# A change to a kernel

A Trainium2 kernel in raw Bass. Each change is traced through the code before it is run; then its result is given, and at the end why.

## The inputs

From the reference program:

~~~python
kernel_name = 'mk_seq_postln_d1_jaxref_r8_635b28'
~~~

The reference program's inputs, by name, type and shape:

~~~text
L0_attn_hidden_states: float32 [4, 256, 512]
L0_attn_in_proj_w: float32 [18560, 512]
L0_attn_conv_w: float32 [10240, 1, 4]
L0_attn_conv_b: float32 [10240]
L0_attn_dt_bias: float32 [128]
L0_attn_A_log: float32 [128]
L0_attn_D: float32 [128]
L0_attn_norm_w: float32 [8192]
L0_attn_out_proj_w: float32 [512, 8192]
L0_ffn_gate_wq: int32 [1376, 512]
L0_ffn_gate_scale: float32 [1376]
L0_ffn_up_wq: int32 [1376, 512]
L0_ffn_up_scale: float32 [1376]
L0_ffn_down_wq: int32 [512, 1376]
L0_ffn_down_scale: float32 [512]
~~~

## The kernel

This version passes the check below. Parts that the changes do not touch are left out, as marked.

~~~python
from contextlib import ExitStack
import numpy as np
import concourse.bass as bass
from concourse import mybir
P = 128
F32, F32R, I32 = mybir.dt.float32, mybir.dt.float32r, mybir.dt.int32
ALU = mybir.AluOpType
ACT = mybir.ActivationFunctionType
AX = mybir.AxisListType
BATCH, L, HID = 4, 256, 512
TOK = BATCH * L
NH, HD, NG, NST = 128, 64, 8, 128
# ... lines 13 to 15 left out
KC = HID // P
TT = TOK // P
NBLK = DIN // P
GB = NBLK // NG
HALF = TOK // 2
SC = L + P
FFN = 1376
FB = -(-FFN // P)
LATE = 8
# ... lines 25 to 29 left out
def build(nc, hid_t, hid_n, dt_pack, bc_pack, in_pack, out_pack, gu_pack, down_pack, ffn_scale,
# ... lines 31 to 33 left out
    with ExitStack() as ctx:
        def sb(name, shape, dt=F32):
            return ctx.enter_context(nc.sbuf_tensor(name, shape, dt))
        def sem(name):
            return ctx.enter_context(nc.semaphore(name))
        x_hi = sb("x_hi", [P, KC, TOK])
        x_lo = sb("x_lo", [P, KC, TOK])
# ... lines 41 to 43 left out
        wo_raw = sb("wo_raw", [P, 2, 514])
# ... lines 45 to 53 left out
        dt_relu, dt_e, dt_l, dt_t = (work[:, (3 + i) * TOK:(4 + i) * TOK] for i in range(4))
        yt_hi = sb("yt_hi", [P, 2, 4, P])
        yt_lo = sb("yt_lo", [P, 2, 4, P])
        acc = sb("acc", [P, TT, HID])
        x_raw = acc[:, :, :].rearrange("p a b -> p (a b)").rearrange("p (k t) -> p k t", k=KC)
# ... lines 59 to 62 left out
        xc = sb("xc", [P, 2, HALF])
# ... lines 64 to 66 left out
        dsc = sq[:, 0:HID // P, :].rearrange("p a b -> p (a b)")
# ... lines 68 to 70 left out
        ident = sb("ident", [P, P])
        ones = sb("ones", [P, 4])
        dtp = sb("dtp", [P, 2])
# ... lines 74 to 80 left out
        std_inv = sb("std_inv", [P, TT])
        fsc = sb("fsc", [P, 2, FB])
        ip = ctx.enter_context(nc.psum_tensor("ip", [P, 2, 512], F32))
        tr = ctx.enter_context(nc.psum_tensor("tr", [P, 2, 512], F32))
        df = ctx.enter_context(nc.psum_tensor("df", [P, 2, 512], F32))
# ... lines 86 to 91 stand in the diff
        g_stored = [sem("g_stored_even"), sem("g_stored_odd")]
        cum_stored, out_stored = sem("cum_stored"), sem("out_stored")
        pool_const, stair_done, x_hi_done, x_lo_done = sem("pool_const"), sem("stair_done"), sem("x_hi_done"), sem("x_lo_done")
        w_hi_done, w_lo_done, prm_done = sem("w_hi_done"), sem("w_lo_done"), sem("prm_done")
        wo_scaled = sem("wo_scaled")
        wo_hi_done, wo_lo_done = sem("wo_hi_done"), sem("wo_lo_done")
        ip_done, ip_free = sem("ip_done"), sem("ip_free")
        dt_pool = sem("dt_pool")
        dt_act, dt_dve, dt_ready = sem("dt_act"), sem("dt_dve"), sem("dt_ready")
        tap0_done, conv_done, tanh_done, silu_done = sem("tap0_done"), sem("conv_done"), sem("tanh_done"), sem("silu_done")
        gtanh_done = sem("gtanh_done")
        g_mm, g_evac, g_masked = sem("g_mm"), sem("g_evac"), sem("g_masked")
        tr_done, tr_free = sem("tr_done"), sem("tr_free")
        exp_done, m_done, diag_done = sem("exp_done"), sem("m_done"), sem("diag_done")
        y_free, y_mul = sem("y_free"), sem("y_mul")
        yhi_done, ylo_done, yt_used = sem("yhi_done"), sem("ylo_done"), sem("yt_used")
        sq_done, red_done, ss_done, ms_done, inv_done = (sem(n) for n in ("sq_done", "red_done", "ss_done", "ms_done", "inv_done"))
        out_done, out_free = sem("out_done"), sem("out_free")
        stat_done, aggr_done, normed = sem("stat_done"), sem("aggr_done"), sem("normed")
        ln_var, ln_inv = sem("ln_var"), sem("ln_inv")
        fsc_done, dsc_in = sem("fsc_done"), sem("dsc_in")
# ... lines 113 to 120 stand in the diff
        def group_loop(engine):
            return nc.Fori(0, NG - 1, engines=bass.OrderedEngineSet([engine.engine]), hint_back_edge=True)
        def r(ap):
            return ap.bitcast(F32R)
        def bc_bank(j):
            return (ip if j < 2 else yp)[:, j % 2, :]
        def bc_act(par):
            return x_act if par else g_act
        def chunk_tile(c):
            return c // 2, 4 * (c % 2)
# ... lines 131 to 140 stand in the diff
            def raw_free(s):
                sp.wait_ge(w_lo_done, s - 1)
                sp.wait_ge(prm_done, s - 1)
            def load_bc(s, par):
                raw_free(s)
                sp.dma_start(w_raw[:, par, :], bc_pack[s - 1]).then_inc(raw_in[par], 16)
            def load_in(k, par):
                raw_free(k + 9)
                sp.dma_start(w_raw[:, par, 0:1029], in_pack[k]).then_inc(raw_in[par], 16)
            def store_g(g, par):
# ... lines 151 to 157 stand in the diff
                for par in range(2):
                    load_bc(pair * 2 + par, par)
                    store_g(pair * 2 + (par - 4), par)
            load_bc(8, 0)
            store_g(4, 0)
# ... lines 163 to 166 left out
            sp.dma_start(g_sb[:, :, :], g_scratch[0]).then_inc(g_in, 16)
            def load_out(k, par):
                sp.wait_ge(y_free, k * 2)
                sp.wait_ge(wo_lo_done, k * 2)
                sp.dma_start(wo_raw[:, par, :], out_pack[k]).then_inc(wo_in[par], 16)
            def load_cum(k, q):
                rows = cum_scratch.rearrange("q (k h) (b t) -> k q (h b) t", h=2, b=2)[k, q]
                to_rows = cum_i[:, q, :, :, :].rearrange("p h b c -> p (h b) c")
                for p in range(0, P, STAIR):
                    for to, of in ((p, p), (L + p, P + p)):
                        n = L - of
                        sp.dma_start(to_rows[p:p + STAIR, :, to:to + n],
                                     rows[:, of:L].unsqueeze(0).broadcast_to([STAIR, 4, n])).then_inc(cum_in[q], 16)
            sp.dma_start(wo_raw[:, 0, :], out_pack[0]).then_inc(wo_in[0], 16)
            sp.wait_ge(dt_dve, 11)
            sp.dma_start(cum_scratch.rearrange("q h t -> h q t"),
                         dt_e[:, :].rearrange("h (q t) -> h q t", q=2)).then_inc(cum_stored, 16)
# ... lines 184 to 188 left out
            for par in range(2):
                sp.wait_ge(g_stored[par], 16 * NG // 2)
# ... lines 191 to 198 left out
            with group_loop(sp) as g:
# ... lines 200 to 203 left out
                sp.dma_start(g_sb[:, :, :], g_scratch[g + 1]).then_inc(g_in, 16)
# ... lines 205 to 208 left out
            def load_gu(n, par):
                if isinstance(n, int) and n < 2:
# ... lines 211 to 213 left out
                sp.dma_start(w_raw[:, par, 0:1024].bitcast(I32), gu_pack[n]).then_inc(f_raw_in[par], 16)
            def load_down(n, par):
                if isinstance(n, int) and n == 0:
                    sp.wait_ge(wo_lo_done, 2 + 2 * NBLK)
                    sp.wait_ge(y_free, 2 + 2 * NBLK)
                    sp.wait_ge(wo_hi_done, NBLK)
                elif isinstance(n, int) and n == 1:
                    pass
                else:
                    sp.wait_ge(fd_lo, n - 1)
# ... lines 224 to 229 stand in the diff
                for par in range(2):
                    load_gu(pair * 2 + par, par)
                    load_down(pair * 2 + par, par)
# ... lines 233 to 240 stand in the diff
            with sp.Fori(0, TT) as t:
                store_out(t)
            sp.wait_ge(out_stored, 16 * TT)
        @block.gpsimd
        def _(pool):
# ... lines 246 to 248 left out
            def split_lo(s, par, cols, taps):
                if taps:
                    pool.wait_ge(ip_free, (s - 1) * 4 - 2)
                pool.wait_ge(w_hi_done, s + 1)
                pool.tensor_tensor(r(w_lo[:, par, 0:cols]), w_raw[:, par, 0:cols], w_hi[:, par, 0:cols],
                                   ALU.subtract).then_inc(w_lo_done, 1)
                if taps:
                    pool.tensor_scalar(prm[:, par, 0:taps], w_raw[:, par, 1024:1024 + taps], 0.5, None,
                                       ALU.mult).then_inc(prm_done, 1)
# ... lines 258 to 262 left out
            def mask_g(g, par):
                m = mask[:, :].rearrange("p (a c) -> p a c", a=3)
                for b in range(BATCH):
                    pool.wait_ge(g_evac, g * 4 + (b + 3))
                    o = g_stage[:, par, b, :].rearrange("p (a c) -> p a c", a=3)
                    pool.tensor_tensor(o, o, m, ALU.mult).then_inc(g_masked, 1)
            pool.wait_ge(w_hi_done, 1)
            pool.tensor_tensor(r(w_lo[:, 0, 0:HID]), w_raw[:, 0, 0:HID], w_hi[:, 0, 0:HID],
                               ALU.subtract).then_inc(w_lo_done, 1)
            pool.sem_inc(prm_done, 1)
            pool.sem_inc(wo_lo_done, 2)
            pool.sem_inc(y_mul, FIRST)
            pool.wait_ge(w_hi_done, 2)
            pool.tensor_tensor(r(w_lo[:, 1, :]), w_raw[:, 1, 0:1024], w_hi[:, 1, :], ALU.subtract).then_inc(w_lo_done, 1)
# ... lines 277 to 296 stand in the diff
            split_lo(10, 0, 1024, 5)
            mask_g(7, 1)
            def inverse_roots(g, final=False):
                for t in range(TT):
                    pool.wait_ge(ms_done, g * TT + (t + 2))
# ... lines 302 to 305 left out
            def gated(k, q, par, kk, g):
                o = slice(q * HALF, (q + 1) * HALF)
# ... lines 308 to 310 left out
                pool.tensor_tensor(y_sb[:, bass.ds(kk, 1), o], x_act[:, par, o].unsqueeze(1),
                                   g_act[:, par, o].unsqueeze(1), ALU.mult).then_inc(y_mul, 1)
            def one(k, par, kk, g, ahead=True):
                pool.wait_ge(wo_hi_done, k + 1)
                pool.tensor_tensor(r(wo_lo[:, bass.ds(kk, 1), :]), wo_raw[:, par, 0:HID].unsqueeze(1),
                                   wo_hi[:, bass.ds(kk, 1), :], ALU.subtract).then_inc(wo_lo_done, 2)
# ... lines 317 to 320 left out
            for par in range(2):
                pool.wait_ge(g_stored[par], 16 * NG // 2)
            with group_loop(pool) as g:
                with pool.Fori(0, GB // 2) as pair:
# ... lines 325 to 327 left out
            with pool.Fori(0, GB // 2 - 1) as pair:
                for par in range(2):
                    one(pair * 2 + ((NG - 1) * GB + par), par, pair * 2 + par, NG - 1)
            for par in range(2):
                one(NBLK - 2 + par, par, GB - 2 + par, NG - 1, ahead=False)
            inverse_roots(NG - 1, final=True)
            for n in range(TT, 2 * TT):
                inverse_std(n)
        @block.scalar
        def _(act):
            act.sem_inc(g_evac, 2)
# ... lines 339 to 354 stand in the diff
                act.activation(dt_e[:, q * HALF:(q + 1) * HALF], ip[:, q, :], ACT.Abs,
                               bias=dtp[:, 0:1]).then_inc(dt_act, 1)
            act.wait_ge(dt_act, 3)
            act.activation(dt_e[:, :], dt_e[:, :], ACT.Exp, scale=-1.0).then_inc(dt_act, 1)
            def tap0(seq, c, bank, buf, col, par):
                act.wait_ge(ip_done, seq + 1)
                act.wait_ge(silu_done, c + 1)
                act.activation(xc[:, buf, :], bank, ACT.Identity, bias=prm[:, par, col + 4:col + 5],
                               scale=prm[:, par, col + 3:col + 4]).then_inc(tap0_done, 1)
            def tanh(seq, buf, dst):
                act.wait_ge(ip_free, seq + 1)
                act.activation(dst, xc[:, buf, :], ACT.Tanh).then_inc(tanh_done, 1)
            def stage_g(g, par, b, first=False):
                act.wait_ge(g_mm, g * 4 + (b + 1))
                if b == 0 and not first:
                    act.wait_ge(g_stored[par], (g - par) * 8)
                act.copy(g_stage[:, par, b, :], df[:, b % 2, 0:SC]).then_inc(g_evac, 1)
            def conv_bc(s, par, stage=0):
                for j in range(1, 5):
                    if stage and 2 <= j < 4:
                        stage_g(s - 2, par, j - 2, first=(stage == 1))
                    if j < 4:
                        tap0(s * 4 + (j - 2), s * 4 + (j - 4), bc_bank(j), j % 2, 5 * (j // 2), par)
                    else:
                        act.wait_ge(prm_done, s + 2)
                        tap0(s * 4 + 2, s * 4, bc_bank(0), 0, 0, 1 - par)
                    i = j - 1
                    tanh(s * 4 + (i - 2), i % 2, bc_act(par)[:, i // 2, (i % 2) * HALF:(i % 2 + 1) * HALF])
                split_hi(s + 2, par)
                if stage:
                    stage_g(s - 2, par, 2)
                    stage_g(s - 2, par, 3)
# ... lines 387 to 390 left out
            act.wait_ge(dt_act, 4)
            act.activation(dt_l[:, :], dt_e[:, :], ACT.Ln, bias=ones[:, 0:1]).then_inc(dt_act, 1)
# ... lines 393 to 429 left out
            def one(k, par, kk, g, ahead=2, last=False):
# ... lines 431 to 441 left out
                act.copy(r(wo_hi[:, bass.ds(kk, 1), :]), wo_raw[:, par, 0:HID].unsqueeze(1)).then_inc(wo_hi_done, 1)
# ... lines 443 to 461 left out
            def burst(g, final=False):
                def square(t):
                    act.wait_ge(red_done, g * TT + (t + 1))
# ... lines 465 to 476 left out
            def gu_hi(n, par):
# ... lines 478 to 482 left out
                act.copy(r(w_hi[:, par, :]), w_raw[:, par, 0:1024].bitcast(I32)).then_inc(f_hi, 1)
            def turned_hi(t):
                act.wait_ge(xt_done, t + 1)
                act.copy(r(x_hi[:, :, t * P:(t + 1) * P]),
                         tr[:, t % 2, :].rearrange("p (k t) -> p k t", k=KC)).then_inc(xt_hi, 1)
            act.wait_ge(g_evac, 2 + NG * BATCH)
            act.wait_ge(tr_free, 4)
            act.wait_ge(stair_done, 6)
            with group_loop(act) as g:
                with act.Fori(0, GB // 2 - 1) as pair:
# ... lines 493 to 495 left out
                one(g * GB + (GB - 1), 1, GB - 1, g, last=True)
                burst(g)
            with act.Fori(0, GB // 2 - 1) as pair:
                for par in range(2):
                    one(pair * 2 + ((NG - 1) * GB + par), par, pair * 2 + par, NG - 1)
            one(NBLK - 2, 0, GB - 2, NG - 1, ahead=1)
# ... lines 502 to 509 stand in the diff
                act.copy(xc[:, 0, :], ip[:, 0, :]).then_inc(fg_evac, 1)
            turned_hi(TT - 2)
            gate_out(0, 0)
            turned_hi(TT - 1)
            act.wait_ge(out_done, NG * TT + 1)
# ... lines 515 to 517 left out
            with act.Fori(1, LATE // 2) as pair:
# ... lines 519 to 529 left out
            def h_split(t, c, par):
                nb = min(4, FB - 4 * c)
                if c == 1 and not (isinstance(t, int) and t == 0):
                    act.wait_ge(fo_done, t)
                elif c == 2 or not (isinstance(t, int) and t == 0):
                    act.wait_ge(h_used, t * 2 + c // 2)
                act.copy(r(yt_hi[:, par, 0:nb, :]), h_sb[:, 4 * c:4 * c + nb, bass.ts(t, P)]).then_inc(h_hi, 1)
            act.wait_ge(fh_done, 2 * LATE + 1)
            h_split(0, 0, 0)
            h_split(0, 1, 1)
            act.wait_ge(fu_done, 2 * FB - 1)
# ... lines 541 to 543 left out
            act.wait_ge(fh_done, 2 * FB + 1)
            h_split(0, 2, 0)
            down_hi(LATE + 2, 0, late_down(LATE + 2)[0])
            for c in range(3):
                h_split(1, c, (1 + c) % 2)
            with act.Fori(1, TT // 2) as pair:
# ... lines 550 to 552 left out
        def _(dve):
            dve.sem_inc(silu_done, 2)
            dve.sem_inc(m_done, 2)
            dve.sem_inc(y_free, 2)
            dve.sem_inc(out_free, 2)
            dve.sem_inc(ylo_done, FIRST)
# ... lines 559 to 571 stand in the diff
                dve.tensor_scalar(dt_relu[:, q * HALF:(q + 1) * HALF], ip[:, q, :], dtp[:, 0:1], 0.0,
                                  ALU.add, ALU.max).then_inc(ip_free, 1)
            def tap(c, s, bank, buf, col, par):
                o = xc[:, buf, :].rearrange("p (b t) -> p b t", b=2)
                i = bank.rearrange("p (b t) -> p b t", b=2)
# ... lines 577 to 580 left out
                dve.scalar_tensor_tensor(o[:, :, s:], i[:, :, :L - s], prm[:, par, col + 3 - s:col + 4 - s],
                                         o[:, :, s:], ALU.mult,
                                         ALU.add).then_inc(conv_done if s < TAPS - 1 else ip_free, 1)
            def silu(c, buf, dst):
                dve.wait_ge(tanh_done, c + 1)
# ... lines 586 to 598 stand in the diff
                        silu(s * 4 + (i - 4), i % 2, bc_act(par)[:, i // 2, (i % 2) * HALF:(i % 2 + 1) * HALF])
                    elif not first:
# ... lines 601 to 617 stand in the diff
            dve.wait_ge(pool_const, 2)
            for b in range(BATCH):
                dve.tensor_tensor_scan(dt_e[:, b * L:(b + 1) * L], scan_ones, dt_t[:, b * L:(b + 1) * L], 0.0,
                                       ALU.mult, ALU.add).then_inc(dt_dve, 1)
            conv_bc(8, 0)
            def x_tap(k, q, s, par):
                tap(k * 2 + (32 + q), s, ip[:, q, :], q, 0, 1 - par)
            def x_silu(k, q, par):
                silu(k * 2 + (32 + q), q, x_act[:, par, q * HALF:(q + 1) * HALF])
            def gate(k, q, par):
                dve.wait_ge(gtanh_done, k * 2 + (q + 1))
                o = g_act[:, par, q * HALF:(q + 1) * HALF]
                dve.scalar_tensor_tensor(o, o, 1.0, ip[:, q, :], ALU.add, ALU.mult).then_inc(ip_free, 1)
            def x_times_dt(k, q, par):
                dve.wait_ge(tr_done, k * 2 + (5 + q))
                o = xs[:, par, 4 * q:4 * q + 4, :].rearrange("p t (h d) -> p t h d", h=2)
                i = tr[:, q, :].rearrange("p (t h d) -> p t h d", t=4, h=2)
                d = dt_tok[:, 4 * q:4 * q + 4, bass.ds(k * 2, 2)].unsqueeze(3).broadcast_to([P, 4, 2, HD])
                dve.tensor_tensor(o, i, d, ALU.mult).then_inc(tr_free, 1)
            for q in range(2):
                dve.wait_ge(tr_done, q + 1)
                dve.tensor_copy(dt_tok[:, 4 * q:4 * q + 4, :],
                                tr[:, q, :].rearrange("p (t h) -> p t h", t=4)).then_inc(tr_free, 1)
            x_tap(0, 0, 1, 0)
# ... lines 642 to 661 stand in the diff
                    dve.wait_ge(diag_done, k * 4 + (b + 1))
                dve.wait_ge(exp_done, k * 8 + (u + 1))
                dve.scalar_tensor_tensor(m_sb[:, u % 4, :], df[:, u % 2, 0:SC], 1.0, g_sb[:, b, :],
                                         ALU.min, ALU.mult).then_inc(m_done, 1)
            def y_skip(k, q, par):
                x = x_act[:, par, q * HALF:(q + 1) * HALF]
                dve.wait_ge(diag_done, k * 4 + (2 * q + 4))
                dve.scalar_tensor_tensor(x, x, wo_raw[:, par, HID + 1:HID + 2], yp[:, q, :],
                                         ALU.mult, ALU.add).then_inc(y_free, 1)
            def one(k, par, g, ahead=True, last=False):
                nxt = 1 - par
                dve.wait_ge(g_in, g * 16 + 16)
# ... lines 674 to 702 left out
            def burst(g, final=False):
                def rest(c):
                    t, b0 = chunk_tile(c)
                    dve.wait_ge(yhi_done, g * (2 * TT) + (c + 1))
                    dve.tensor_tensor(r(yt_lo[:, c % 2, :, :]), y_sb[:, b0:b0 + 4, t * P:(t + 1) * P],
                                      yt_hi[:, c % 2, :, :], ALU.subtract).then_inc(ylo_done, 1)
                def sum_squares(t):
                    dve.wait_ge(sq_done, g * TT + (t + 1))
                    dve.wait_ge(ss_done, g * TT + (t + 1))
                    dve.tensor_reduce(red[:, :], sq[:, :, :].rearrange("p k t -> p t k"), AX.X,
                                      ALU.add).then_inc(red_done, 1)
# ... lines 714 to 724 left out
                for t in range(TT):
                    dve.wait_ge(ss_done, g * TT + (t + 2))
                    dve.tensor_scalar(ms[:, t:t + 1], yp[:, 0, SS + t:SS + t + 1], 1.0 / (GB * P), 4 * EPS,
                                      ALU.mult, ALU.add).then_inc(ms_done, 1)
# ... lines 729 to 733 left out
                    dve.scalar_tensor_tensor(acc[:, t, :], ip[:, t % 2, :], inv[:, t:t + 1], acc[:, t, :],
                                             ALU.mult, ALU.add).then_inc(out_free, 1)
                    if t + 1 < TT:
                        rest(2 * t + 3)
                    if final:
                        dve.wait_ge(out_free, (NG - 1) * TT + (t + 3))
# ... lines 740 to 743 left out
            def moments(n):
                t = n % TT
                dve.bn_stats(stats[:, t, :], acc[:, t, :]).then_inc(stat_done, 1)
# ... lines 747 to 749 left out
                dve.tensor_scalar(var[:, t:t + 1], mv[:, t, 1:2], EPS, None, ALU.add).then_inc(ln_var, 1)
            def normalize(n):
                t = n % TT
                dve.wait_ge(ln_inv, n + 1)
                dve.tensor_scalar(acc[:, t, :], acc[:, t, :], mv[:, t, 0:1], std_inv[:, t:t + 1], ALU.subtract,
                                  ALU.mult).then_inc(normed, 1)
            def turned_lo(t):
                dve.wait_ge(xt_hi, t + 1)
                o = slice(t * P, (t + 1) * P)
                dve.tensor_tensor(r(x_lo[:, :, o]), tr[:, t % 2, :].rearrange("p (k t) -> p k t", k=KC),
                                  x_hi[:, :, o], ALU.subtract).then_inc(xt_lo, 1)
            def gu_lo(n, par):
                dve.wait_ge(f_hi, n + 1)
                dve.tensor_tensor(r(w_lo[:, par, :]), w_raw[:, par, 0:1024].bitcast(I32), w_hi[:, par, :],
                                  ALU.subtract).then_inc(f_lo, 1)
            dve.wait_ge(acc_in, 16)
            with group_loop(dve) as g:
                with dve.Fori(0, GB // 2 - 1) as pair:
# ... lines 768 to 770 left out
                one(g * GB + (GB - 1), 1, g, last=True)
                burst(g)
            with dve.Fori(0, GB // 2 - 1) as pair:
                for par in range(2):
                    one(pair * 2 + ((NG - 1) * GB + par), par, NG - 1)
# ... lines 776 to 784 stand in the diff
            def times_up(n, q):
                dve.wait_ge(fg_evac, n * 2 + (q + 2))
                dve.wait_ge(fu_done, n * 2 + (q + 1))
# ... lines 788 to 795 stand in the diff
            dve.wait_ge(fsc_done, 1)
            times_up(0, 0)
            times_up(0, 1)
            with dve.Fori(1, LATE // 2) as pair:
# ... lines 800 to 810 stand in the diff
            def h_rest(t, c, par):
                nb = min(4, FB - 4 * c)
                dve.wait_ge(h_hi, t * 3 + (c + 1))
                dve.tensor_tensor(r(yt_lo[:, par, 0:nb, :]), h_sb[:, 4 * c:4 * c + nb, bass.ts(t, P)],
                                  yt_hi[:, par, 0:nb, :], ALU.subtract).then_inc(h_lo, 1)
            dve.wait_ge(fh_done, 2 * LATE + 1)
# ... lines 817 to 826 stand in the diff
                if t + 1 < TT:
# ... lines 828 to 841 stand in the diff
        def _(pe):
            pe.sem_inc(diag_done, 2)
            pe.sem_inc(out_done, FIRST)
            pe.sem_inc(yt_used, FIRST)
            pe.sem_inc(ss_done, FIRST)
            def project(par, part, q, bank):
                n = 0
                for c in range(KC):
                    at = part * HID + c * P
                    for w, x in ((w_hi, x_hi), (w_hi, x_lo), (w_lo, x_hi)):
                        last = pe.matmul(bank, r(w[:, par, at:at + P]), r(x[:, c, q * HALF:(q + 1) * HALF]),
                                         start=(n == 0), stop=(n == 3 * KC - 1))
                        n += 1
                return last
            def unit(s, par, j):
                if j == 0:
                    pe.wait_ge(w_lo_done, s + 1)
                pe.wait_ge(ip_free, s * 4 + (j - 3))
                project(par, j // 2, j % 2, ip[:, j % 2, :]).then_inc(ip_done, 1)
            def bc_unit(s, par, j):
                if j == 0:
                    pe.wait_ge(w_lo_done, s + 1)
                pe.wait_ge(ip_free, s * 4 + (j - 5))
                project(par, j // 2, j % 2, bc_bank(j)).then_inc(ip_done, 1)
# ... lines 866 to 877 stand in the diff
            pe.wait_ge(w_lo_done, 2)
            for j in range(4):
                if j < 2:
                    pe.wait_ge(ip_free, j + 1)
                project(1, j // 2, j % 2, bc_bank(j)).then_inc(ip_done, 1)
            def group_scores(g, par, b):
                if b == 0:
                    pe.wait_ge(silu_done, g * 4 + 6)
                pe.wait_ge(g_evac, g * 4 + (b + 1))
                bc = bc_act(1 - par)
                pe.matmul(df[:, b % 2, 0:L], bc[:, 0, b * L:b * L + P], bc[:, 1, b * L:(b + 1) * L],
                          start=True, stop=True)
                pe.matmul(df[:, b % 2, L:SC], bc[:, 0, b * L + P:(b + 1) * L], bc[:, 1, b * L + P:(b + 1) * L],
                          start=True, stop=True).then_inc(g_mm, 1)
            def step(g, par, of):
                of(g + 2, par, 0)
                of(g + 2, par, 1)
                group_scores(g, par, 0)
                of(g + 2, par, 2)
                group_scores(g, par, 1)
                of(g + 2, par, 3)
                group_scores(g, par, 2)
                group_scores(g, par, 3)
            with pe.Fori(0, NG // 2 - 1) as pair:
# ... lines 902 to 926 stand in the diff
            def scan(k, b, par):
                q, o = b // 2, (b % 2) * L
                if b % 2 == 0:
                    pe.wait_ge(tr_free, k * 2 + (5 + q))
                    pe.wait_ge(y_free, k * 2 + (q + 1))
                pe.wait_ge(m_done, k * 8 + (2 * b + 4))
                for j in range(2):
                    for h in range(2):
                        cols = slice(0, L) if j == 0 else slice(L, SC)
                        last = pe.matmul(yp[h * HD:(h + 1) * HD, q, o + j * P:o + L],
# ... lines 937 to 939 left out
                last.then_inc(diag_done, 1)
# ... lines 941 to 952 left out
            def turn_normed(t):
# ... lines 954 to 956 left out
                for c in range(KC):
                    last = pe.transpose(tr[:, t % 2, c * P:(c + 1) * P], acc[:, t, c * P:(c + 1) * P], ident[:, :])
                last.then_inc(xt_done, 1)
            def burst(g, read, final=False):
                pe.wait_ge(wo_lo_done, g * (2 * GB) + (2 * GB + 2))
                for c in range(2 * TT):
# ... lines 963 to 972 left out
                    if c % 2 == 1:
                        pe.wait_ge(red_done, g * TT + (t + 2))
# ... lines 975 to 978 left out
                    for i, n in parts:
# ... lines 980 to 982 left out
                        last = pe.matmul(ip[:, t % 2, :], r(y[:, c % 2, i, :]), r(w[:, b0 + i, :]),
                                         start=(c % 2 == 0 and (i, n) == (0, 0)), stop=(c % 2 == 1 and (i, n) == (3, 2)))
                    last.then_inc(yt_used if c % 2 == 0 else out_done, 1)
# ... lines 986 to 998 left out
            def gate_up(n, par):
                pe.wait_ge(f_lo, n + 1)
                for q in range(2):
                    pe.wait_ge(fg_evac, n * 2 + (q + 1))
                    project(par, 0, q, ip[:, 0, :]).then_inc(fg_done, 1)
                    pe.wait_ge(fh_done, n * 2 + (q + 1))
                    project(par, 1, q, ip[:, 1, :]).then_inc(fu_done, 1)
            pe.wait_ge(f_lo, 1)
            pe.wait_ge(xt_lo, TT // 2)
            pe.wait_ge(out_free, NG * TT + 1)
            project(0, 0, 0, ip[:, 0, :]).then_inc(fg_done, 1)
            turn_normed(TT - 1)
            pe.wait_ge(out_free, NG * TT + 2)
            project(0, 1, 0, ip[:, 1, :]).then_inc(fu_done, 1)
            pe.wait_ge(xt_lo, TT)
            pe.wait_ge(fg_evac, 2)
            project(0, 0, 1, ip[:, 0, :]).then_inc(fg_done, 1)
            pe.wait_ge(fh_done, 2)
            project(0, 1, 1, ip[:, 1, :]).then_inc(fu_done, 1)
            gate_up(1, 1)
            with pe.Fori(1, FB // 2) as pair:
# ... lines 1020 to 1026 stand in the diff
                    nb = min(4, FB - 4 * c)
                    par = (3 * half + c) % 2
                    pe.wait_ge(h_lo, t * 3 + (c + 1))
                    pe.wait_ge(fd_lo, LATE if c < 2 else FB)
                    for i in range(nb):
                        blk = 4 * c + i
                        for n in range(3):
                            y = yt_hi if n < 2 else yt_lo
                            w = (wo_lo if n == 1 else wo_hi)[:, blk, :] if blk < LATE else late_down(blk)[n % 2]
                            last = pe.matmul(ip[:, half, :], r(y[:, par, i, :]), r(w), start=(blk == 0 and n == 0),
                                             stop=(blk == FB - 1 and n == 2))
                    if c < 2:
                        last.then_inc(h_used, 1)
                last.then_inc(fo_done, 1)
# ... lines 1041 to 1043 left out
def kernel(**inputs):
# ... lines 1045 to 1057 left out
    dt_pack = _np.concatenate([w[2 * nb + 2 * NG], a["L0_attn_dt_bias"][:, None], a["L0_attn_A_log"][:, None]], 1)
# ... lines 1059 to 1090 left out
~~~

## The check

Each version is built for the chip and then run in the instruction-level simulator with its race detector on. The run must end, and the outputs must be finite and agree with the reference within bounds. A version can fail by a data race, a semaphore race, a deadlock, NaN or inf, wrong values, a read of memory that it has not written, or a refusal by the build. The simulator fills memory that was never written with NaN and refuses most reads of bytes that still belong to an earlier tile. The race detector takes semaphore waits and drains, with what follows from them, as order. Queue order serves between TensorE's matmuls and transposes, except in the row-tile case below; on another engine it does not order a compute instruction's write after an earlier compute instruction's read, whatever the distance. It also counts as data races, when nothing orders them, two engines on one PSUM bank and 32-partition quadrant, reads included; two matmuls from different row tiles of one tiling mode into one bank and quadrant; and two Pool instructions in which different Q7 cores both read or both write the same 16 partitions, the cores being counted from each operand's start partition. A wait on an engine's compute instruction covers its earlier compute instructions. Most reads of SBUF or PSUM bytes last written under another tensor's name are refused, padding included.

## Change 1, to the kernel above

~~~diff
--- before.py
+++ after.py
@@ -86,6 +86,7 @@
         yp = ctx.enter_context(nc.psum_tensor("yp", [P, 2, 512], F32))
         SS = 448
         x_in, c_in, acc_in, g_in = [sem(f"x_in{c}") for c in range(KC)], sem("c_in"), sem("acc_in"), sem("g_in")
+        dtp_in = sem("dtp_in")
         raw_in = [sem("raw_in_even"), sem("raw_in_odd")]
         wo_in = [sem("wo_in_even"), sem("wo_in_odd")]
         cum_in = [sem("cum_in0"), sem("cum_in1")]
@@ -113,8 +114,9 @@
         xt_done, xt_hi, xt_lo = sem("xt_done"), sem("xt_hi"), sem("xt_lo")
         f_raw_in, fd_raw_in = [sem("f_raw_in_even"), sem("f_raw_in_odd")], [sem("fd_raw_in_even"), sem("fd_raw_in_odd")]
         f_hi, f_lo, fd_hi, fd_lo = sem("f_hi"), sem("f_lo"), sem("fd_hi"), sem("fd_lo")
+        fd_scaled = sem("fd_scaled")
         fg_done, fu_done, fg_evac, fh_done = sem("fg_done"), sem("fu_done"), sem("fg_evac"), sem("fh_done")
-        h_hi, h_lo, h_used, fo_done, fo_free, fo_step = (sem(n) for n in ("h_hi", "h_lo", "h_used", "fo_done", "fo_free", "fo_step"))
+        h_hi, h_lo, h_used, fo_done, fo_free = (sem(n) for n in ("h_hi", "h_lo", "h_used", "fo_done", "fo_free"))
         def late_down(n):
             return x_hi[:, n - LATE, 0:HID], x_lo[:, n - LATE, 0:HID]
         block = ctx.enter_context(nc.Block())
@@ -131,10 +133,13 @@
         @block.sync
         def _(sp):
             sp.dma_start(w_raw[:, 0, 0:HID], dt_pack[:, 0:HID]).then_inc(raw_in[0], 16)
-            for c in range(KC):
-                sp.dma_start(x_raw[:, c, :], hid_t[:, c, :]).then_inc(x_in[c], 16)
+            for q in range(2):
+                o = slice(q * HALF, (q + 1) * HALF)
+                for c in range(KC):
+                    sp.dma_start(x_raw[:, c, o], hid_t[:, c, o]).then_inc(x_in[c], 16)
+                if q == 0:
+                    sp.dma_start(dtp[:, :], dt_pack[:, HID:HID + 2]).then_inc(dtp_in, 16)
             sp.dma_start(w_raw[:, 1, :], bc_pack[0]).then_inc(raw_in[1], 16)
-            sp.dma_start(dtp[:, :], dt_pack[:, HID:HID + 2]).then_inc(c_in, 16)
             sp.dma_start(mask[:, :], causal).then_inc(c_in, 16)
             sp.dma_start(ident[:, :], ident_in).then_inc(c_in, 16)
             sp.dma_start(fsc[:, :, :], ffn_scale).then_inc(c_in, 16)
@@ -151,7 +156,7 @@
                 sp.wait_ge(g_masked, g * 4 + 4)
                 sp.dma_start(g_scratch[g], g_stage[:, par, :, :]).then_inc(g_stored[par], 16)
             load_bc(2, 0)
-            sp.wait_ge(x_lo_done, KC)
+            sp.wait_ge(x_lo_done, 2 * KC)
             sp.dma_start(acc[:, :, :], hid_n).then_inc(acc_in, 16)
             load_bc(3, 1)
             with sp.Fori(2, 4) as pair:
@@ -224,6 +229,8 @@
                 sp.dma_start(wo_raw[:, par, 0:HID].bitcast(I32), down_pack[n]).then_inc(fd_raw_in[par], 16)
             load_gu(0, 0)
             load_gu(1, 1)
+            sp.wait_ge(red_done, NG * TT + 1)
+            sp.dma_start(dsc, down_scale.broadcast_to([P, HID])).then_inc(dsc_in, 16)
             load_down(0, 0)
             load_down(1, 1)
             with sp.Fori(1, LATE // 2) as pair:
@@ -233,8 +240,6 @@
             for n in range(LATE, FB):
                 load_gu(n, n % 2)
                 load_down(n, n % 2)
-            sp.wait_ge(red_done, NG * TT + 1)
-            sp.dma_start(dsc, down_scale.broadcast_to([P, HID])).then_inc(dsc_in, 16)
             def store_out(t):
                 sp.wait_ge(normed, t + (TT + 1))
                 sp.dma_start(out[:, t, :], acc[:, t, :]).then_inc(out_stored, 16)
@@ -277,20 +282,25 @@
             pool.tensor_scalar(prm[:, 1, :], w_raw[:, 1, 1024:1034], 0.5, None, ALU.mult).then_inc(prm_done, 1)
             split_lo(2, 0, 1024, 10)
             split_lo(3, 1, 1024, 10)
+            pool.wait_ge(c_in, 16 * 3)
             mask_g(0, 0)
             split_lo(4, 0, 1024, 10)
+            mask_g(1, 1)
+            split_lo(5, 1, 1024, 10)
+            mask_g(2, 0)
+            split_lo(6, 0, 1024, 10)
             pool.wait_ge(dt_dve, 7)
             pool.tensor_tensor(dt_l[:, :], dt_l[:, :], dt_t[:, :], ALU.mult).then_inc(dt_pool, 1)
+            mask_g(3, 1)
+            split_lo(7, 1, 1024, 10)
             pool.wait_ge(dt_pool, 1)
             pool.tensor_tensor(dt_l[:, :], dt_l[:, :], dt_e[:, :], ALU.mult).then_inc(dt_pool, 1)
+            mask_g(4, 0)
+            split_lo(8, 0, 1024, 10)
             pool.wait_ge(dt_pool, 2)
             pool.tensor_tensor(dt_l[:, :], dt_l[:, :], dt_relu[:, :], ALU.add).then_inc(dt_ready, 1)
             pool.wait_ge(dt_ready, 1)
             pool.tensor_scalar(dt_t[:, :], dt_l[:, :], rate[:, 0:1], -1.0, ALU.mult, ALU.mult).then_inc(dt_pool, 1)
-            with pool.Fori(2, 4) as pair:
-                for par in range(2):
-                    mask_g(pair * 2 + (par - 3), 1 - par)
-                    split_lo(pair * 2 + (par + 1), 1 - par, 1024, 10)
             mask_g(5, 1)
             split_lo(9, 1, 1024, 5)
             mask_g(6, 0)
@@ -339,16 +349,18 @@
             act.sem_inc(fg_evac, FIRST)
             act.wait_ge(raw_in[0], 16)
             act.copy(r(w_hi[:, 0, 0:HID]), w_raw[:, 0, 0:HID]).then_inc(w_hi_done, 1)
-            for c in range(KC):
-                act.wait_ge(x_in[c], 16)
-                act.copy(r(x_hi[:, c, :]), x_raw[:, c, :]).then_inc(x_hi_done, 1)
+            for q in range(2):
+                o = slice(q * HALF, (q + 1) * HALF)
+                for c in range(KC):
+                    act.wait_ge(x_in[c], 16 * (q + 1))
+                    act.copy(r(x_hi[:, c, o]), x_raw[:, c, o]).then_inc(x_hi_done, 1)
             def split_hi(s, par):
                 act.wait_ge(raw_in[par], (s - par) * 8 + 16)
                 act.wait_ge(ip_done, (s - 2) * 4 + 2)
                 act.copy(r(w_hi[:, par, :]), w_raw[:, par, 0:1024]).then_inc(w_hi_done, 1)
             act.wait_ge(raw_in[1], 16)
             act.copy(r(w_hi[:, 1, :]), w_raw[:, 1, 0:1024]).then_inc(w_hi_done, 1)
-            act.wait_ge(c_in, 16 * 4)
+            act.wait_ge(dtp_in, 16)
             act.activation(rate[:, :], dtp[:, 1:2], ACT.Exp).then_inc(dt_act, 1)
             for q in range(2):
                 act.wait_ge(ip_done, q + 1)
@@ -502,8 +514,11 @@
             one(NBLK - 1, 1, GB - 1, NG - 1, ahead=0, last=True)
             burst(NG - 1, final=True)
             def down_hi(n, par, dst):
-                act.wait_ge(fd_raw_in[par], (n - par) * 8 + 16)
-                act.copy(r(dst), wo_raw[:, par, 0:HID].bitcast(I32)).then_inc(fd_hi, 1)
+                act.wait_ge(fd_scaled, n + 1)
+                src = wo_raw[:, par, 0:HID]
+                if not isinstance(n, int):
+                    src = src.unsqueeze(1)
+                act.copy(r(dst), src).then_inc(fd_hi, 1)
             def gate_out(n, q):
                 act.wait_ge(fg_done, n * 2 + (q + 1))
                 act.wait_ge(fh_done, n * 2 + (q + 1))
@@ -559,13 +574,16 @@
             dve.sem_inc(ms_done, FIRST)
             dve.sem_inc(red_done, FIRST)
             dve.sem_inc(fh_done, FIRST)
+            dve.sem_inc(fo_free, 1)
             for p in range(STAIR, P, STAIR):
                 for o in (0, L):
                     dve.memset(cum_i[p:p + STAIR, :, :, :, o:o + p], MASKED).then_inc(stair_done, 1)
-            for c in range(KC):
-                dve.wait_ge(x_hi_done, c + 1)
-                dve.tensor_tensor(r(x_lo[:, c, :]), x_raw[:, c, :], x_hi[:, c, :], ALU.subtract).then_inc(x_lo_done, 1)
-            dve.wait_ge(c_in, 16 * 4)
+            for q in range(2):
+                o = slice(q * HALF, (q + 1) * HALF)
+                for c in range(KC):
+                    dve.wait_ge(x_hi_done, q * KC + c + 1)
+                    dve.tensor_tensor(r(x_lo[:, c, o]), x_raw[:, c, o], x_hi[:, c, o], ALU.subtract).then_inc(x_lo_done, 1)
+            dve.wait_ge(dtp_in, 16)
             for q in range(2):
                 dve.wait_ge(ip_done, q + 1)
                 dve.wait_ge(dt_act, q + 2)
@@ -586,13 +604,26 @@
                 dve.scalar_tensor_tensor(dst, dst, 1.0, xc[:, buf, :], ALU.add, ALU.mult).then_inc(silu_done, 1)
             def last_silu(s, par):
                 silu(s * 4 - 1, 1, bc_act(par)[:, 1, HALF:TOK])
-            def conv_bc(s, par, first=False, reciprocals=False):
+            def dt_one(j):
+                if j == 0:
+                    dve.wait_ge(dt_act, 4)
+                    dve.tensor_scalar(dt_t[:, :], dt_e[:, :], 1.0, 1.0, ALU.add, ALU.subtract).then_inc(dt_dve, 1)
+                elif j == 1:
+                    dve.wait_ge(dt_act, 5)
+                    dve.wait_ge(dt_dve, 1)
+                    dve.scalar_tensor_tensor(dt_l[:, :], dt_t[:, :], 0.0, dt_l[:, :], ALU.is_equal,
+                                             ALU.add).then_inc(dt_dve, 1)
+                elif j == 2:
+                    dve.wait_ge(dt_dve, 2)
+                    dve.scalar_tensor_tensor(dt_t[:, :], dt_t[:, :], 0.0, dt_t[:, :], ALU.is_equal,
+                                             ALU.add).then_inc(dt_dve, 1)
+            def reciprocal(j):
+                if j == 0:
+                    dve.wait_ge(dt_dve, 3)
+                o = dt_t[:, j * L:(j + 1) * L]
+                dve.reciprocal(o, o).then_inc(dt_dve, 1)
+            def conv_bc(s, par, first=False, ones_at=False, reciprocals=()):
                 for j in range(4):
-                    if reciprocals:
-                        if j == 0:
-                            dve.wait_ge(dt_dve, 3)
-                        o = dt_t[:, j * L:(j + 1) * L]
-                        dve.reciprocal(o, o).then_inc(dt_dve, 1)
                     tap(s * 4 + (j - 4), 1, bc_bank(j), j % 2, 5 * (j // 2), par)
                     if j >= 1:
                         i = j - 1
@@ -601,17 +632,16 @@
                         last_silu(s - 1, 1 - par)
                     for back in (2, 3):
                         tap(s * 4 + (j - 4), back, bc_bank(j), j % 2, 5 * (j // 2), par)
+                    if ones_at:
+                        dt_one(j)
+                    if j % 2 == 1 and reciprocals:
+                        reciprocal(reciprocals[j // 2])
             conv_bc(1, 1, first=True)
             conv_bc(2, 0)
-            dve.wait_ge(dt_act, 4)
-            dve.tensor_scalar(dt_t[:, :], dt_e[:, :], 1.0, 1.0, ALU.add, ALU.subtract).then_inc(dt_dve, 1)
-            dve.wait_ge(dt_act, 5)
-            dve.wait_ge(dt_dve, 1)
-            dve.scalar_tensor_tensor(dt_l[:, :], dt_t[:, :], 0.0, dt_l[:, :], ALU.is_equal, ALU.add).then_inc(dt_dve, 1)
-            dve.wait_ge(dt_dve, 2)
-            dve.scalar_tensor_tensor(dt_t[:, :], dt_t[:, :], 0.0, dt_t[:, :], ALU.is_equal, ALU.add).then_inc(dt_dve, 1)
-            conv_bc(3, 1, reciprocals=True)
-            with dve.Fori(2, 4) as pair:
+            conv_bc(3, 1, ones_at=True)
+            conv_bc(4, 0, reciprocals=(0, 1))
+            conv_bc(5, 1, reciprocals=(2, 3))
+            with dve.Fori(3, 4) as pair:
                 for par in range(2):
                     conv_bc(pair * 2 + par, par)
             dve.wait_ge(dt_pool, 3)
@@ -642,20 +672,20 @@
             last_silu(NG, 0)
             x_tap(0, 0, 2, 0)
             x_tap(0, 0, 3, 0)
-            x_tap(0, 1, 1, 0)
-            x_silu(0, 0, 0)
-            x_tap(0, 1, 2, 0)
-            x_tap(0, 1, 3, 0)
-            x_silu(0, 1, 0)
-            gate(0, 0, 0)
-            gate(0, 1, 0)
             for q in range(2):
                 dve.wait_ge(tr_done, q + 3)
                 dve.tensor_scalar(neg_cum_j[:, 4 * q:4 * q + 4, :], tr[:, q, :].rearrange("p (t h) -> p t h", t=4),
                                   -1.0, None, ALU.mult).then_inc(tr_free, 1)
+            x_tap(0, 1, 1, 0)
+            x_tap(0, 1, 2, 0)
+            x_tap(0, 1, 3, 0)
+            x_silu(0, 0, 0)
+            x_silu(0, 1, 0)
+            x_times_dt(0, 0, 0)
+            gate(0, 0, 0)
             dve.wait_ge(tr_free, 4)
-            x_times_dt(0, 0, 0)
             x_times_dt(0, 1, 0)
+            gate(0, 1, 0)
             def score(k, b, h):
                 u = 2 * b + h
                 if h == 0:
@@ -776,9 +806,13 @@
             one(NBLK - 2, 0, NG - 1)
             one(NBLK - 1, 1, NG - 1, ahead=False, last=True)
             burst(NG - 1, final=True)
+            def down_scaled(n, par):
+                dve.wait_ge(fd_raw_in[par], (n - par) * 8 + 16)
+                dve.tensor_tensor(wo_raw[:, par, 0:HID], wo_raw[:, par, 0:HID].bitcast(I32), dsc,
+                                  ALU.mult).then_inc(fd_scaled, 1)
             def down_lo(n, par, dst, hi):
                 dve.wait_ge(fd_hi, n + 1)
-                src = wo_raw[:, par, 0:HID].bitcast(I32)
+                src = wo_raw[:, par, 0:HID]
                 if not isinstance(n, int):
                     src = src.unsqueeze(1)
                 dve.tensor_tensor(r(dst), src, hi, ALU.subtract).then_inc(fd_lo, 1)
@@ -788,8 +822,12 @@
                 dve.scalar_tensor_tensor(h_sb[:, bass.ds(n, 1), q * HALF:(q + 1) * HALF], ip[:, 1, :].unsqueeze(1),
                                          fsc[:, 0, bass.ds(n, 1)], xc[:, 0, :].unsqueeze(1), ALU.mult,
                                          ALU.mult).then_inc(fh_done, 1)
+            dve.wait_ge(c_in, 16 * 3)
             dve.tensor_tensor(fsc[:, 0, :], fsc[:, 0, :], fsc[:, 1, :], ALU.mult).then_inc(fsc_done, 1)
             turned_lo(TT - 2)
+            dve.wait_ge(dsc_in, 16)
+            down_scaled(0, 0)
+            down_scaled(1, 1)
             turned_lo(TT - 1)
             down_lo(0, 0, wo_lo[:, 0, :], wo_hi[:, 0, :])
             down_lo(1, 1, wo_lo[:, 1, :], wo_hi[:, 1, :])
@@ -800,11 +838,14 @@
                 for par in range(2):
                     n = pair * 2 + par
                     gu_lo(n, par)
+                    down_scaled(n, par)
                     times_up(n - 1, 0)
                     down_lo(n, par, wo_lo[:, bass.ds(n, 1), :], wo_hi[:, bass.ds(n, 1), :])
                     times_up(n - 1, 1)
             for n in range(LATE, FB):
                 gu_lo(n, n % 2)
+                if n < LATE + 2:
+                    down_scaled(n, n % 2)
                 times_up(n - 1, 0)
                 times_up(n - 1, 1)
             times_up(FB - 1, 0)
@@ -817,10 +858,11 @@
             h_rest(0, 0, 0)
             h_rest(0, 1, 1)
             down_lo(LATE, 0, *late_down(LATE)[::-1])
+            down_scaled(LATE + 2, 0)
             down_lo(LATE + 1, 1, *late_down(LATE + 1)[::-1])
             times_up(FB - 1, 1)
             dve.wait_ge(fh_done, 2 * FB + 1)
-            dve.sem_inc(fo_free, 2)
+            dve.sem_inc(fo_free, 1)
             h_rest(0, 2, 0)
             down_lo(LATE + 2, 0, *late_down(LATE + 2)[::-1])
             for t in range(TT):
@@ -828,14 +870,10 @@
                     h_rest(t + 1, 0, (t + 1) % 2)
                     h_rest(t + 1, 1, t % 2)
                 dve.wait_ge(fo_done, t + 1)
-                if t == 0:
-                    dve.wait_ge(dsc_in, 16)
-                dve.tensor_tensor(xc[:, 0, :], ip[:, t % 2, :], dsc, ALU.mult).then_inc(fo_free, 1)
-                dve.wait_ge(fo_free, t + 3)
-                dve.tensor_tensor(acc[:, t, :], acc[:, t, :], xc[:, 0, :], ALU.add).then_inc(fo_step, 1)
+                dve.tensor_tensor(acc[:, t, :], acc[:, t, :], ip[:, t % 2, :], ALU.add).then_inc(fo_free, 1)
                 if t + 1 < TT:
                     h_rest(t + 1, 2, (t + 1) % 2)
-                dve.wait_ge(fo_step, t + 1)
+                dve.wait_ge(fo_free, t + 3)
                 moments(TT + t)
                 normalize(TT + t)
         @block.tensor
@@ -866,12 +904,12 @@
             for q in range(2):
                 for i, (w, x) in enumerate(((w_hi, x_hi), (w_lo, x_hi), (w_hi, x_lo))):
                     for c in range(KC):
-                        if q == 0 and i == 0:
-                            pe.wait_ge(x_hi_done, c + 1)
+                        if i == 0:
+                            pe.wait_ge(x_hi_done, q * KC + c + 1)
                         if q == 0 and i == 1 and c == 0:
                             pe.wait_ge(w_lo_done, 1)
-                        if q == 0 and i == 2:
-                            pe.wait_ge(x_lo_done, c + 1)
+                        if i == 2:
+                            pe.wait_ge(x_lo_done, q * KC + c + 1)
                         last = pe.matmul(ip[:, q, :], r(w[:, 0, c * P:(c + 1) * P]), r(x[:, c, q * HALF:(q + 1) * HALF]),
                                          start=(i == 0 and c == 0), stop=(i == 2 and c == KC - 1))
                 last.then_inc(ip_done, 1)
@@ -902,25 +940,32 @@
                 for par in range(2):
                     step(pair * 2 + par, par, bc_unit)
             step(NG - 2, 0, bc_unit)
-            pe.wait_ge(c_in, 16 * 4)
+            pe.wait_ge(c_in, 16 * 3)
             pe.wait_ge(dt_ready, 1)
             for q in range(2):
                 for t in range(4):
                     last = pe.transpose(tr[:, q, t * P:(t + 1) * P], dt_l[:, (4 * q + t) * P:(4 * q + t + 1) * P], ident[:, :])
                 last.then_inc(tr_done, 1)
-            step(NG - 1, 1, unit)
+            unit(NG + 1, 1, 0)
+            unit(NG + 1, 1, 1)
+            pe.wait_ge(dt_dve, 11)
+            for q in range(2):
+                pe.wait_ge(tr_free, q + 1)
+                for t in range(4):
+                    last = pe.transpose(tr[:, q, t * P:(t + 1) * P], dt_e[:, (4 * q + t) * P:(4 * q + t + 1) * P], ident[:, :])
+                last.then_inc(tr_done, 1)
+            group_scores(NG - 1, 1, 0)
+            unit(NG + 1, 1, 2)
+            group_scores(NG - 1, 1, 1)
+            unit(NG + 1, 1, 3)
+            group_scores(NG - 1, 1, 2)
+            group_scores(NG - 1, 1, 3)
             def turn(k, q, par):
                 pe.wait_ge(silu_done, k * 2 + (35 + q))
                 pe.wait_ge(tr_free, k * 2 + (3 + q))
                 for t in range(4):
                     last = pe.transpose(tr[:, q, t * P:(t + 1) * P], x_act[:, par, (4 * q + t) * P:(4 * q + t + 1) * P],
                                         ident[:, :])
-                last.then_inc(tr_done, 1)
-            pe.wait_ge(dt_dve, 11)
-            for q in range(2):
-                pe.wait_ge(tr_free, q + 1)
-                for t in range(4):
-                    last = pe.transpose(tr[:, q, t * P:(t + 1) * P], dt_e[:, (4 * q + t) * P:(4 * q + t + 1) * P], ident[:, :])
                 last.then_inc(tr_done, 1)
             turn(0, 0, 0)
             turn(0, 1, 0)
@@ -1020,7 +1065,7 @@
                 for par in range(2):
                     gate_up(pair * 2 + par, par)
             gate_up(FB - 1, 0)
-            pe.wait_ge(fh_done, 2 * FB + 1)
+            pe.wait_ge(fg_evac, 2 * FB + 1)
             def down(t, half):
                 pe.wait_ge(fo_free, t + 1)
                 for c in range(3):
~~~

### Trace

1. Hunks in order.
 - `dtp_in` and `fd_scaled` are added; `fo_step` is dropped.
 - SP loads `x_raw` in two halves per chunk, both on `x_in[c]`. The `dtp` load moves between the halves onto `dtp_in`.
 - The `x_lo_done` wait before the `acc` load becomes `2 * KC`.
 - The `dsc` load moves ahead of `load_down(0, 0)`.
 - Pool unrolls mask/split and interleaves the `dt_l` chain, with a `c_in` wait of 48.
 - Act copies `x_hi` by halves, waits `dtp_in`, and `down_hi` waits `fd_scaled`.
 - DVE gives `fo_free` a seed of 1, halves `x_lo`, spreads the dt steps and reciprocals, reorders the x/gate prologue, adds `down_scaled`, and does a single add into `acc`.
 - PE uses per-half x waits, moves the `dt_e` transposes into the step of group 7, and replaces `fh_done` by `fg_evac` before `down`.

2. Input load. KC = 512/128 = 4, HALF = 512. SP issues, with no wait between them, q=0: `sp.dma_start(x_raw[:, c, o], hid_t[:, c, o]).then_inc(x_in[c], 16)` for c=0..3, then `dtp`, then q=1 for c=0..3 with the same four semaphores. Total per `x_in[c]` is 32. Consumer on Act: `act.wait_ge(x_in[c], 16 * (q + 1))`, so 16 for q=0 and 32 for q=1. Question: can 16 be met without the first half of chunk c having landed? Both DMAs on `x_in[0]` can be in flight together, since nothing on SP waits between them. The Trainium skill (DMA page) says that up to 16 engines finish independently, that each adds its own +1, and that with two DMAs in flight on one semaphore a wait for the first one's count can pass on early completions of the second. It also says completion is not FIFO per issuing engine. For c=0 the count 16 may be, say, 12 from the first half and 4 from the second. Is there any other line that orders the second DMA after the wait? The q=1 DMAs carry no `wait_ge`, and the only Act wait before is `raw_in[0]`, for another buffer. The 16-wait stays ambiguous; the 32-wait is a full total and is sound. The same holds for c=1, 2, 3.

3. What hangs on that wait: `act.copy(r(x_hi[:, c, o]), x_raw[:, c, o])` for o=0:512, then DVE's `x_lo`, which waits `x_hi_done`, c+1. Both read the first half of `x_raw` with no other proof of arrival.

4. Comparison with other shared DMA semaphores. `raw_in[par]`: `load_bc(s, par)` waits `w_lo_done` s-1 first, which follows the consumption of the previous load, so only one is in flight. `fd_raw_in[par]`: `load_down(n)` waits `fd_lo` n-1, again one in flight. `c_in` now has three DMAs printed (mask, ident, fsc) and every wait is 48, a full total. `dtp_in` has one DMA and waits of 16. `x_in` at 16 alone is a partial count.

5. x consumers. `x_hi_done` reaches 8; DVE waits q*4+c+1, PE likewise for i=0; `x_lo_done` likewise for i=2. For i=1, x_hi of that half is covered by i=0. SP's `acc` load (which overlays `x_raw`) waits 8, all `x_lo` done. Closed.

6. dt chain. DVE in `conv_bc(3)`: `dt_one` brings `dt_dve` to 1, 2, 3. `conv_bc(4)` gives reciprocals 0, 1 and `conv_bc(5)` 2, 3, so 7. Scans give 11. Pool waits 7 after `split_lo(6)`. Does conv 5 need anything Pool does later? Its weights need `split_lo(5)`; Act's `stage_g(3)` waits `g_stored[1]` at (3-1)*8 = 16, given by group 1, masked before. The load for s=7 waits `w_lo_done` 6. No cycle. The Act placement of `Ln` is in lines left out, but the earlier DVE already required it before conv 3.

7. PE transposes. `tr_done` runs 1, 2 (dt_l), 3, 4 (dt_e), 5, 6 (x). The dt_e ones wait `dt_dve` 11 and `tr_free` 1, 2, given by `dt_tok` copies after `conv_bc(8)`; that conv needs only units up to s=8, issued in the step of NG-2. DVE takes `neg_cum_j` at `tr_done` 3, 4 and then waits `tr_free` 4 before the second `x_times_dt`. Closed.

8. Down weights. `down_scaled(n, par)` waits `fd_raw_in[par]`: n=0: 16; n=6: 64; n=10: 96, six even loads. FB = 11. `load_down(10)` waits `fd_lo` 9, given by `down_lo(LATE)`, which DVE issues before `down_scaled(LATE + 2, 0)`. Overwrite of `wo_raw` by the next DMA waits `fd_lo`, which follows `fd_hi` and `fd_scaled`. Mixed int32/fp32 inputs, fp32 SBUF output on DVE: no PSUM operand. Act's loop order for `down_hi` is in lines left out.

9. `dsc` overlays `sq`; its load waits `red_done` NG*TT+1, the full count with seed 1, so the last reduction has read `sq`. SP blocks there, but the final burst needs no later SP load among the printed lines.

10. Down matmuls. `fg_evac` 23 = 2*11+1 means Act has read the last `ip[:, 0, :]`; `down(0, 0)` waits `fo_free` 1, the seed, and writes bank 0 while DVE reads bank 1. `down(1)` waits 2, given after `fh_done` 23. `down(2)` waits 3, after the first add read bank 0. DVE's `fo_free` t+3 equals 2 plus t+1 adds, so `moments` follows its add. For t=7 it is 10. Closed.

11. Weighing. Everything but the input load, and what steps 6 and 8 leave to lines left out, closes on the printed lines. The four waits `x_in[c]` at 16 can be met by increments from two unordered DMAs; this is present in the first instructions, on any schedule as an ordering question. It is also a possible early read of `x_raw`, but the ambiguity of the wait itself comes first. Finite, correct values in a given run would not remove it. The forecast is a semaphore race on `x_in`.

Verdict before the run: it fails with a semaphore race (chance of passing: 8 in 100).

### Result

The version failed with a semaphore race.

~~~text
SemaphoreRace: Activation (I-1240) waits for semaphore $100 x_in0 >= 16, which can be met by SP (I-53) (incremented it to 16) and also by SP (I-58) (incremented it to 32): on hardware the wait may pass after either.
~~~

## Trying a fix

Step 2 found this fault. The Activation wait is `act.wait_ge(x_in[c], 16 * (q + 1))` for c=0, q=0; SP's I-53 and I-58 are the two half loads of chunk 0, reaching 16 and 32. Each half load needs its own semaphore, for all four chunks.

~~~diff
--- before.py
+++ after.py
@@ -86,5 +86,5 @@
         yp = ctx.enter_context(nc.psum_tensor("yp", [P, 2, 512], F32))
         SS = 448
-        x_in, c_in, acc_in, g_in = [sem(f"x_in{c}") for c in range(KC)], sem("c_in"), sem("acc_in"), sem("g_in")
+        x_in, c_in, acc_in, g_in = [sem(f"x_in{c}") for c in range(2 * KC)], sem("c_in"), sem("acc_in"), sem("g_in")
         dtp_in = sem("dtp_in")
         raw_in = [sem("raw_in_even"), sem("raw_in_odd")]
@@ -137,5 +137,5 @@
                 o = slice(q * HALF, (q + 1) * HALF)
                 for c in range(KC):
-                    sp.dma_start(x_raw[:, c, o], hid_t[:, c, o]).then_inc(x_in[c], 16)
+                    sp.dma_start(x_raw[:, c, o], hid_t[:, c, o]).then_inc(x_in[q * KC + c], 16)
                 if q == 0:
                     sp.dma_start(dtp[:, :], dt_pack[:, HID:HID + 2]).then_inc(dtp_in, 16)
@@ -353,5 +353,5 @@
                 o = slice(q * HALF, (q + 1) * HALF)
                 for c in range(KC):
-                    act.wait_ge(x_in[c], 16 * (q + 1))
+                    act.wait_ge(x_in[q * KC + c], 16)
                     act.copy(r(x_hi[:, c, o]), x_raw[:, c, o]).then_inc(x_hi_done, 1)
             def split_hi(s, par):
~~~

Eight semaphores serve eight half loads, each raised once to 16 and awaited at 16, so no other DMA can meet a wait. Four more semaphores stay well below the core's 256 by the printed declarations. The halves still load and copy separately. The remaining risk is a second fault hidden by this early one, most likely in the reordered `dt` chain or the down-weight scaling, whose Activation side rests partly on left-out lines. Chance of passing: 83 in 100.

The patched version passed the check.

The run confirms the cause and the patch; the patched version was not run on a chip. It cures the fault: each half load alone can meet its wait. No order is added and nothing of the change is given up, at the price of four semaphores. An SP wait on `x_hi_done` before each q=1 load would likely serve too, but would give up part of the overlap of the two halves. The hidden fault that the forecast feared, resting partly on left-out lines, did not show.

## Why change 1 failed

The deciding rule is in the message: a wait must not be one that different, unordered increments can meet. Before the change each `x_in[c]` had one DMA, so 16 was its full total and had one source.

A chip is at risk too. The Trainium skill's DMA page says completion is not FIFO per issuing engine, and that a shared semaphore's count can fill from a later DMA's early engine completions. The copy into `x_hi` could then read part of `x_raw` before it lands. Stale data from this kernel on a chip: not run.

The trace in hindsight. The forecast before the first run was right. Step 2 decided it, and step 4 set this wait apart from those on `raw_in`, `fd_raw_in`, `c_in` and `dtp_in`.

Step 8 left the order of Act's `down_hi` to left-out lines. Step 6 wrongly put the `Ln` there too: its line, `act.activation(dt_l[:, :], dt_e[:, :], ACT.Ln, bias=ones[:, 0:1]).then_inc(dt_act, 1)`, is printed, and only Act's lines around it are left out, so its place among the `conv_bc` calls stayed open. The patched version passed with `down_scaled(LATE + 2, 0)` and the spread dt steps where change 1 put them, so neither open point hid a fault that the check finds.

To carry over. When a change splits one DMA into several on the same semaphore, check each wait below the full total: if nothing orders the later DMA after that wait, or after the increments that the wait counts, give each part its own semaphore or add such an order.
